# A change to a kernel

A Trainium2 kernel in raw Bass. Each change is traced through the code before it is run; then its result is given, and at the end why.

## The inputs

The reference program's inputs, by name, type and shape:

~~~text
x: float32 [4, 1024, 512]
cond_1024: float32 [4, 512]
itok_BxS_2_50255: int32 [4, 1024]
L0_cond_Wq1: float32 [512, 512]
L0_cond_bq1: float32 [512]
L0_cond_Wq2: float32 [512, 512]
L0_cond_bq2: float32 [512]
L0_cond_Wk1: float32 [512, 512]
L0_cond_bk1: float32 [512]
L0_cond_Wk2: float32 [512, 512]
L0_cond_bk2: float32 [512]
L0_cond_Wv: float32 [1024, 512]
L0_cond_bv: float32 [512]
L0_cond_alpha: float32 []
L1_cond_time_maa_k: float32 [512]
L1_cond_time_maa_r: float32 [512]
L1_cond_w_recept: float32 [512, 512]
L1_cond_w_key: float32 [16, 512, 1024]
L1_cond_w_value: float32 [16, 1024, 512]
~~~

## The kernel

This version passes the check below. Parts that the changes do not touch are left out, as marked.

~~~python
from contextlib import ExitStack
import concourse.bass as bass
from concourse import mybir
F32 = mybir.dt.float32
F32R = mybir.dt.float32r
I32 = mybir.dt.int32
U32 = mybir.dt.uint32
ACT = mybir.ActivationFunctionType
ALU = mybir.AluOpType
AX = mybir.AxisListType
P = 128
HASH_PRIME = 5099
MIN_CAPACITY = 4
def build(nc, A):
    B, S, D = A["x"].shape
    E, _, F = A["w_key"].shape
    N = B * S
    CAP = max(MIN_CAPACITY, N // E)
    DC = D // P
    J = S // P
    JH = J // 2
    SH = S // 2
    FC = F // P
    CT = CAP // P
    NT = B * J
# ... lines 26 to 30 left out
    assert (D, J, FC, CT, E) == (512, 8, 8, 2, 16)
# ... lines 32 to 39 left out
    with ExitStack() as ctx:
        def sem(name):
            return ctx.enter_context(nc.semaphore(name))
        def alloc(stack):
            return lambda name, shape, dt: stack.enter_context(nc.sbuf_tensor(name, shape, dt))
        sb = alloc(ctx)
        ident = sb("ident", [P, P], F32)
# ... lines 47 to 49 left out
        scat_idx = sb("scat_idx", [P, NT], I32)
        gath_idx = sb("gath_idx", [P, NT], I32)
        idx_now = sb("idx_now", [P, J], I32)
        dx = sb("dx", [P, D], F32)
        xk = sb("xk", [P, 2, D], F32)
        b_row = sb("b_row", [P, D], F32)
        x_before = sb("x_before", [P, D], F32)
        alpha = sb("alpha", [P, 1], F32)
        u_col = sb("u_col", [P, DC, 2], F32)
        neg_max = sb("neg_max", [P, J], F32)
        row_sum = sb("row_sum", [P, J], F32)
        row_inv = sb("row_inv", [P, J], F32)
        with ExitStack() as room:
            sbs = alloc(room)
            wq_raw = sbs("wq_raw", [P, DC, D], F32)
            wk_raw = sbs("wk_raw", [P, DC, D], F32)
            wv2_raw = sbs("wv2_raw", [P, DC, D], F32)
            wqT_hi = sbs("wqT_hi", [P, DC, D], F32R)
# ... lines 68 to 73 stand in the diff
            x_in = sba("x_in", [P, JH, D], F32)
            m_hi = sba("m_hi", [P, DC, D], F32R)
            m_lo = sba("m_lo", [P, DC, D], F32R)
            wv_hi = sba("wv_hi", [P, DC, D], F32R)
            wv_lo = sba("wv_lo", [P, DC, D], F32R)
            xT_hi = sba("xT_hi", [P, DC, S], F32R)
            xT_lo = sba("xT_lo", [P, DC, S], F32R)
# ... lines 81 to 86 stand in the diff
                sbs = alloc(inner)
                wv1_raw = sbs("wv1_raw", [P, DC, D], F32)
                upper = sbs("upper", [P, P], F32)
                ones = sbs("ones", [P, P], F32)
                cond4 = sbs("cond4", [B, D], F32)
                bq4 = sbs("bq4", [DC, P], F32)
                condT = sbs("condT", [P, DC, B], F32)
                bq_hi = sbs("bq_hi", [P, DC, 2], F32R)
                bq_lo = sbs("bq_lo", [P, DC, 2], F32R)
                bv4 = sbs("bv4", [B, D], F32)
                crow4 = sbs("crow4", [B, D], F32)
# ... lines 98 to 116 stand in the diff
        with ExitStack() as room:
            sbm = alloc(room)
            w_raw = sbm("w_raw", [P, RAW, 2 * D], F32)
            wu_hi = sbm("wu_hi", [P, UNITS, 2 * D], F32R)
            wu_lo = sbm("wu_lo", [P, UNITS, 2 * D], F32R)
            with ExitStack() as inner:
                sbf = alloc(inner)
                xrT_hi = sbf("xrT_hi", [P, 2, D], F32R)
                xrT_lo = sbf("xrT_lo", [P, 2, D], F32R)
            with ExitStack() as inner:
                wr_raw = alloc(inner)("wr_raw", [P, DC, D], F32)
            xe_hi = sbm("xe_hi", [P, DC, CAP], F32R)
            xe_lo = sbm("xe_lo", [P, DC, CAP], F32R)
            h_hi = sbm("h_hi", [P, FC, CAP], F32R)
            h_lo = sbm("h_lo", [P, FC, CAP], F32R)
            xrow = sbm("xrow", [P, CT, D], F32)
            with ExitStack() as inner:
                xr = alloc(inner)("xr", [P, 2, D], F32)
            relu = sbm("relu", [P, 2, CAP], F32)
            hsq = sbm("hsq", [P, 2, CAP], F32)
            y_out = sbm("y_out", [P, CT, D], F32)
            wrT_hi = sbm("wrT_hi", [P, DC, D], F32R)
            wrT_lo = sbm("wrT_lo", [P, DC, D], F32R)
            gate_early = sbm("gate_early", [P, 3, D], F32)
        with ExitStack() as room:
            sbf = alloc(room)
            y_got = sbf("y_got", [P, J, D], F32)
            res = sbf("res", [P, RES, D], F32)
            gate = sbf("gate", [P, J, D], F32)
# ... lines 146 to 154 stand in the diff
        ld_tok, ld_small, ld_x1, ld_brow, ld_wr, ld_before = (
            sem(n) for n in ("ld_tok", "ld_small", "ld_x1", "ld_brow", "ld_wr", "ld_before"))
        ld_raw = [sem(f"ld_raw{i}") for i in range(RAW)]
        ld_xrow = sem("ld_xrow")
        consts_ok, own_ok, tot_ok, earlier_done, index_ok = (
            sem(n) for n in ("consts_ok", "own_ok", "tot_ok", "earlier_done", "index_ok"))
        misc_done, misc_ok = sem("misc_done"), sem("misc_ok")
        mean_ok, wv_hi_ok, wv_lo_ok, crow_ok, crow_stored = (
# ... lines 163 to 168 stand in the diff
        shift_out, shift_in = sem("shift_out"), sem("shift_in")
        scattered = [sem(f"scattered{i}") for i in range(2)]
        t_done, t_hi, t_lo = sem("t_done"), sem("t_hi"), sem("t_lo")
        v_used, w_hi, w_lo = sem("v_used"), sem("w_hi"), sem("w_lo")
        h_done, relu_ok, h_hi_ok, h_lo_ok = sem("h_done"), sem("relu_ok"), sem("h_hi_ok"), sem("h_lo_ok")
        y_done, y_copied = sem("y_done"), sem("y_copied")
        y_stored = [sem(f"y_stored{i}") for i in range(CT)]
        xr_ok, g_t_done, g_t_hi, g_t_lo = sem("xr_ok"), sem("g_t_done"), sem("g_t_hi"), sem("g_t_lo")
        g_done, gate_ok, res_ok = sem("g_done"), sem("gate_ok"), sem("res_ok")
        y_here = [sem(f"y_here{i}") for i in range(J)]
        stored = [sem(f"stored{i}") for i in range(RES)]
        settled = sem("settled")
        dve_chain, pool_chain = sem("dve_chain"), sem("pool_chain")
        inv_ok, xr_sub, xr_mul = sem("inv_ok"), sem("xr_sub"), sem("xr_mul")
        vsum_step, xk_step, idx_copied, hsq_ok, scaled, scaled_pool = (
# ... lines 184 to 190 stand in the diff
            return OUT(b, 12 + i if i < 3 else 16 + i)
        def HI(b, k):
            return HI0 + 16 * b + k
        def W(e, u):
            return UNITS * e + u
        def MT(e, g):
            return DC + 2 * e + g
        def half(p):
            return 1 - p
# ... lines 200 to 205 stand in the diff
        def pool_scales(k):
            return k in POOL_SCALES
        def scaled_at(b, k):
            mine = [i for i in range(J) if pool_scales(i) == pool_scales(k)]
            return len(mine) * b + mine.index(k) + 1
        def gate_at(b, k):
            return gate_early[:, k, :] if isinstance(b, int) and b == 0 and k < EARLY else gate[:, k, :]
        def tile(b, j):
            return x1[:, bass.ds((b * J + j) * D, D)]
        def batch_of(view, b):
            return view[b] if isinstance(b, int) else view[bass.ds(b, 1)].rearrange("a p n -> (a p) n")
        block = ctx.enter_context(nc.Block())
        @block.sync
        def _(sp):
            x_in_flat = x_in[:].rearrange("p j d -> p (j d)")
            sp.dma_start(wq_raw[:], A["Wq2"].rearrange("(c p) e -> p c e", p=P)).then_inc(ld_wq, 16)
            sp.dma_start(wk_raw[:], A["Wk2"].rearrange("(c p) e -> p c e", p=P)).then_inc(ld_wk, 16)
            sp.dma_start(x_in_flat, x_v[0][:, half(0) * JH * D:(half(0) + 1) * JH * D]).then_inc(ld_x, 16)
            sp.dma_start(wv1_raw[:], A["Wv"][0:D, :].rearrange("(c p) e -> p c e", p=P)).then_inc(ld_wv1, 16)
            def load_half(b, p, after):
                h = half(p)
                sp.wait_ge(tr_done, after + 1)
                sp.dma_start(x_in_flat, batch_of(x_v, b)[:, h * JH * D:(h + 1) * JH * D]).then_inc(ld_x, 16)
            def load_residual(b):
                sp.dma_start(x1[:, bass.ds(b * J * D, J * D)], batch_of(x_v, b)).then_inc(ld_x1, 16)
            def load_row(b):
                sp.dma_start(b_row[:], crow_dram[bass.ds(b, 1), :].partition_broadcast(P)).then_inc(ld_brow, 16)
            load_half(0, 1, TR(0, 3))
            sp.dma_start(wv2_raw[:], A["Wv"][D:2 * D, :].rearrange("(c p) e -> p c e", p=P)).then_inc(ld_wv2, 16)
            sp.wait_ge(crow_ok, 1)
            sp.dma_start(crow_dram, crow4[:]).then_inc(crow_stored, 16)
            load_half(1, 0, TR(0, 7))
            sp.wait_ge(wv_lo_ok, 1)
            load_residual(0)
            sp.wait_ge(crow_stored, 16)
            load_row(0)
            sp.wait_ge(consts_ok, 1)
            sp.dma_start(xk_dram[0:N, :].rearrange("(p r) d -> p r d", p=P),
                         dx[:].unsqueeze(1).broadcast_to((P, N // P, D))).then_inc(zeroed, 16)
            def batch_loads(b, last):
                load_half(b, 1, TR(b, 3))
# ... lines 247 to 252 stand in the diff
            with sp.Fori(1, B - 1) as b:
                batch_loads(b, False)
            batch_loads(B - 1, True)
            def load_unit(e, u):
                if u < KU:
                    src = wkey_v[bass.ds(e, 1), :, :, u * CAP:(u + 1) * CAP].rearrange("a p c f -> (a p) c f")
                    dst = w_raw[:, u % RAW, :].rearrange("p (c f) -> p c f", c=DC)
                else:
                    v = 2 * (u - KU)
                    src = wval_v[bass.ds(e, 1), :, v:v + 2, :].rearrange("a p k d -> (a p) k d")
                    dst = w_raw[:, u % RAW, :].rearrange("p (k d) -> p k d", k=2)
                sp.dma_start(dst, src).then_inc(ld_raw[u % RAW], 16)
            def load_rows(e):
                sp.dma_start(xrow[:], xk_dram[bass.ds(e * CAP, CAP), :].rearrange("(t p) d -> p t d", p=P)
                             ).then_inc(ld_xrow, 16)
# ... lines 268 to 274 stand in the diff
            load_rows(0)
            def load_before(b):
                sp.dma_start(x_before[:], batch_of(shift_dram[:, 0:P, :], b)).then_inc(ld_before, 16)
            load_before(0)
            def expert_loads(e, first, last):
                for u in range(RAW if first else 0, UNITS):
                    sp.wait_ge(w_lo, W(e, u) - RAW + 1)
                    load_unit(e, u)
                if not last:
                    sp.wait_ge(t_done, MT(e, 1) + 1)
                    load_rows(e + 1)
            expert_loads(0, True, False)
            with sp.Fori(1, E - 1) as e:
                expert_loads(e, False, False)
            expert_loads(E - 1, False, True)
            def batch_results(b, ahead):
                for k in range(J):
                    j = gate_tile(b, k)
                    sp.wait_ge(res_ok, b * J + k + 1)
                    sp.dma_start(batch_of(out_v, b)[:, j * D:(j + 1) * D], res[:, k % RES, :]
                                 ).then_inc(stored[k % RES], 16)
                    if k == JH and ahead:
                        sp.wait_ge(xr_ok, (b + 1) * J + 1)
                        load_before(b + 2)
            sp.wait_ge(xr_ok, EARLY + 1)
            load_before(1)
            batch_results(0, True)
            with sp.Fori(1, B - 2) as b:
# ... lines 303 to 305 left out
            for q in stored:
                sp.wait_ge(q, 16 * NT // RES)
        @block.scalar
        def _(act):
            def hi(out, in_, done, bias=0.0, scale=1.0, func=ACT.Copy):
                nc.scalar.activation(out, in_, func, bias=bias, scale=scale).then_inc(done, 1)
            def tr_split(n, out):
                act.wait_ge(tr_done, n + 1)
                hi(out, tr_bank(n), tr_hi)
            act.dma_start(tok[:].rearrange("p (b j) -> p b j", b=B),
                          A["tok"].rearrange("b (p j) -> p b j", p=P)).then_inc(ld_tok, 16)
# ... lines 317 to 325 left out
            def x_split(b, p):
                h = half(p)
                for c in range(DC):
                    act.wait_ge(tr_done, TR(b, DC * p + c) + 1)
                    hi(xT_hi[:, c, h * SH:(h + 1) * SH], tr_bank(TR0 + DC * p + c), tr_hi)
            x_split(0, 0)
            act.wait_ge(misc_done, 1)
            for k in range(2):
                op = nc.scalar.activation(bq_hi[:, :, k], misc_ps[:, 0:DC], ACT.Copy)
            op.then_inc(misc_ok, 1)
            for k in range(DC):
                act.wait_ge(out_done, k + 1)
                hi(m_hi[:, k, :], out_bank(k), out_hi, scale=SCALE)
            def z_split(b, k0):
# ... lines 340 to 345 stand in the diff
                x_split(b, 1)
                if first:
                    act.wait_ge(crow_ok, 1)
                z_split(b, 0)
                if first:
                    act.wait_ge(ld_wv2, 16)
                    nc.scalar.activation(wv_hi[:].rearrange("p c n -> p (c n)"),
                                         wv2_raw[:].rearrange("p c n -> p (c n)"), ACT.Copy).then_inc(wv_hi_ok, 1)
                for i in range(J):
# ... lines 355 to 372 stand in the diff
            with act.Fori(1, B) as b:
                batch(b, False)
# ... lines 375 to 381 stand in the diff
                    elif u < UNITS - 1:
                        act.wait_ge(v_used, (KU - 1) * (e - 1) + u - KU + 1)
                    else:
                        act.wait_ge(y_done, CT * e)
                hi(wu_hi[:, u, :], w_raw[:, u % RAW, :], w_hi)
            def rows_split(e):
                for g in range(2):
                    act.wait_ge(t_done, MT(e, g) + 1)
                    hi(xe_hi[:, 2 * g:2 * g + 2, :].rearrange("p a n -> p (a n)"), ps[:, g, :], t_hi)
            def copy_y_half(e, t):
                act.wait_ge(y_done, CT * e + t + 1)
                act.wait_ge(y_stored[t], 16 * e)
                nc.scalar.activation(y_out[:, t, :], ps[:, 6 + t, :], ACT.Copy).then_inc(y_copied, 1)
            def copy_y(e):
                for t in range(CT):
                    copy_y_half(e, t)
            def hidden(e, first):
                for f in range(FC):
                    act.wait_ge(h_done, FC * e + f + 1)
                    if not (first and f < 2):
                        act.wait_ge(h_lo_ok, FC * e + f - 1)
                    nc.scalar.activation(relu[:, f % 2, :], ps[:, 2 + f % 4, 0:CAP], ACT.Relu).then_inc(relu_ok, 1)
                    act.wait_ge(relu_ok, FC * e + f + 1)
                    nc.scalar.activation(h_hi[:, f, :], relu[:, f % 2, :], ACT.Square).then_inc(h_hi_ok, 1)
                    if f % 2:
                        unit_split(e, KU + f // 2, first)
            def gate_split(n, k, first):
                act.wait_ge(g_t_done, n + 1)
                if not (first and k < 2):
                    act.wait_ge(g_done, n - 1)
                hi(xrT_hi[:, k % 2, :], ps[:, k % 2, :], g_t_hi)
            def sigmoid(b, k, first):
                n = b * J + k
                act.wait_ge(g_done, n + 1)
                if not first:
                    act.wait_ge(scaled_pool if pool_scales(k) else scaled, scaled_at(b - 1, k))
                nc.scalar.activation(gate_at(b, k), ps[:, 6 + k % 2, :], ACT.Sigmoid).then_inc(gate_ok, 1)
# ... lines 419 to 421 left out
            for g in range(DC):
                act.wait_ge(t_done, g + 1)
                hi(wrT_hi[:, g, :], ps[:, g % 2, :], t_hi)
# ... lines 425 to 431 left out
            with act.Fori(1, E) as e:
# ... lines 433 to 437 left out
            copy_y_half(E - 1, 0)
            gate_split(EARLY, EARLY, True)
            copy_y_half(E - 1, 1)
# ... lines 441 to 443 left out
            def gates(b, first):
                for k in range(J):
# ... lines 446 to 448 left out
                    else:
                        sigmoid(b - 1, J - 1, first)
# ... lines 451 to 455 left out
        def _(dve):
            chain = [0]
            def link(op):
                chain[0] += 1
                op.then_inc(dve_chain, 1)
                dve.wait_ge(dve_chain, chain[0])
            tt, ts, stt = nc.vector.tensor_tensor, nc.vector.tensor_scalar, nc.vector.scalar_tensor_tensor
            def lo(out, in_, hi_part, done):
                tt(out, in_, hi_part.bitcast(F32), ALU.subtract).then_inc(done, 1)
            for k in range(2 * DC):
                dve.wait_ge(tr_hi, k + 1)
                lo((wqT_lo, wkT_lo)[k // DC][:, k % DC, :], tr_bank(k), (wqT_hi, wkT_hi)[k // DC][:, k % DC, :], tr_lo)
            def x_split(b, p):
                h = half(p)
                for c in range(DC):
                    dve.wait_ge(tr_hi, TR(b, DC * p + c) + 1)
                    lo(xT_lo[:, c, h * SH:(h + 1) * SH], tr_bank(TR0 + DC * p + c),
                       xT_hi[:, c, h * SH:(h + 1) * SH], tr_lo)
            x_split(0, 0)
            dve.wait_ge(misc_ok, 1)
            for k in range(2):
                tt(bq_lo[:, :, k], misc_ps[:, 0:DC], bq_hi[:, :, k].bitcast(F32), ALU.subtract)
            nc.vector.tensor_copy(condT[:].rearrange("p c b -> p (c b)"), misc_ps[:, DC:DC + DC * B]
# ... lines 479 to 481 left out
            link(ts(rest[:], alpha[:], -1.0, 1.0, ALU.mult, ALU.add))
            ts(mean_w[:], mean_w[:], alpha[:], None, ALU.mult).then_inc(mean_ok, 1)
            dve.wait_ge(ld_tok, 16)
            link(ts(e_int[:], tok[:], E - 1, None, ALU.bitwise_and))
            link(ts(tok[:], e_int[:], float(HASH_PRIME % E), None, ALU.mult))
            link(ts(e_int[:], tok[:], E - 1, None, ALU.bitwise_and))
            link(nc.vector.tensor_copy(e_f[:], e_int[:]))
            oh = onehot[:].rearrange("p b j e -> p (b j) e")
            for e in range(E):
                op = ts(oh[:, :, e], e_f[:], float(e), None, ALU.is_equal)
            link(op)
            link(nc.vector.tensor_reduce(tot[:], onehot[:].rearrange("p b j e -> p b e j"), AX.X, ALU.add))
            link(nc.vector.memset(earlier[:], 0.0))
            for b in range(1, B - 1):
                link(tt(earlier[:, b, :], earlier[:, b - 1, :], tot[:, b - 1, :], ALU.add))
            tt(earlier[:, B - 1, :], earlier[:, B - 2, :], tot[:, B - 2, :], ALU.add).then_inc(tot_ok, 1)
            for k in range(DC):
                dve.wait_ge(out_hi, k + 1)
                stt(m_lo[:, k, :], out_bank(k), SCALE, m_hi[:, k, :].bitcast(F32), ALU.mult, ALU.subtract
                    ).then_inc(out_free, 1)
            dve.wait_ge(out_done, 5)
            ts(u_col[:].rearrange("p c k -> p (c k)"), out_bank(4)[:, 0:2 * DC], SCALE, None, ALU.mult
               ).then_inc(out_free, 1)
            dve.wait_ge(out_done, 6)
# ... lines 506 to 514 stand in the diff
                link(tt(rank_f, rank_f, onehot[:].rearrange("p b j e -> p (b j e)"), ALU.mult))
                link(nc.vector.tensor_reduce(pos[:], rank[:].rearrange("p b j e -> p (b j) e"), AX.X, ALU.add))
                link(ts(keep[:], pos[:], float(CAP), None, ALU.is_lt))
                link(stt(slot[:], e_f[:], float(CAP), pos[:], ALU.mult, ALU.add))
                dve.wait_ge(own_ok, 1)
                link(nc.vector.tensor_copy(own_f[:], own_i[:]))
                link(tt(diff[:], slot[:], own_f[:], ALU.subtract))
                link(tt(diff[:], diff[:], keep[:], ALU.mult))
                link(tt(scat_idx[:], diff[:], own_f[:], ALU.add))
                link(ts(diff[:], slot[:], float(-N), None, ALU.add))
                link(tt(diff[:], diff[:], keep[:], ALU.mult))
                ts(gath_idx[:], diff[:], float(N), None, ALU.add).then_inc(index_ok, 1)
            def pv_evacuate(b, i):
                dve.wait_ge(out_done, PV(b, i) + 1)
                dve.wait_ge(ld_x1, 16 * (b + 1))
                dve.wait_ge(inv_ok, b * J + i + 1)
                row = tile(b, query(i))
                stt(row, out_bank(PV(0, i)), row_inv[:, i:i + 1], row, ALU.mult, ALU.add
                    ).then_inc(out_free, 1)
            def z_split(b, k0, h0):
                for c in range(DC):
# ... lines 536 to 541 stand in the diff
                    pv_evacuate(b - 1, J - 1)
                x_split(b, 1)
                z_split(b, 0, 0)
                if first:
                    dve.wait_ge(wv_hi_ok, 1)
                    lo(wv_lo[:].rearrange("p c n -> p (c n)"), wv2_raw[:].rearrange("p c n -> p (c n)"),
                       wv_hi[:].rearrange("p c n -> p (c n)"), wv_lo_ok)
                for i in range(J):
# ... lines 550 to 572 stand in the diff
                        z_split(b, 15, 12)
            batch(0, True)
            with dve.Fori(1, B) as b:
                batch(b, False)
            def unit_split(e, u):
                dve.wait_ge(w_hi, W(e, u) + 1)
                lo(wu_lo[:, u, :], w_raw[:, u % RAW, :], wu_hi[:, u, :], w_lo)
            def rows_split(e):
                for g in range(2):
                    dve.wait_ge(t_hi, MT(e, g) + 1)
                    lo(xe_lo[:, 2 * g:2 * g + 2, :].rearrange("p a n -> p (a n)"), ps[:, g, :],
                       xe_hi[:, 2 * g:2 * g + 2, :].rearrange("p a n -> p (a n)"), t_lo)
            def shifted_rows(b, k, rows):
                n, j = b * J + k, gate_tile(b, k)
                if j == 0:
                    dve.wait_ge(ld_before, 16 * (b + 1))
                before = x_before[:] if j == 0 else tile(b, j - 1)
                row = rows[:, k % 2, :]
                tt(row, before, tile(b, j), ALU.subtract).then_inc(xr_sub, 1)
                dve.wait_ge(xr_sub, n + 1)
                tt(row, row, mr_row[:], ALU.mult).then_inc(xr_mul, 1)
                dve.wait_ge(xr_mul, n + 1)
                tt(row, row, tile(b, j), ALU.add).then_inc(xr_ok, 1)
# ... lines 596 to 602 stand in the diff
            pv_evacuate(B - 1, J - 1)
            for g in range(DC):
                dve.wait_ge(t_hi, g + 1)
                lo(wrT_lo[:, g, :], ps[:, g % 2, :], wrT_hi[:, g, :], t_lo)
            for k in range(EARLY):
                gate_split(k, k)
                if k + 2 < EARLY:
                    dve.wait_ge(g_t_done, k + 1)
                    shifted_rows(0, k + 2, xr_early)
            for u in range(KU):
                unit_split(0, u)
            rows_split(0)
            for u in range(KU, UNITS):
                unit_split(0, u)
            with dve.Fori(1, E) as e:
# ... lines 618 to 625 left out
            dve.wait_ge(h_lo_ok, FC * E)
            dve.wait_ge(x1_ok, NT)
# ... lines 628 to 651 left out
            gate_split(NT - 1, 1)
# ... lines 653 to 655 left out
        def _(pool):
            chain = [0]
            def link(op):
                chain[0] += 1
                op.then_inc(pool_chain, 1)
                pool.wait_ge(pool_chain, chain[0])
# ... lines 662 to 664 left out
            link(nc.gpsimd.memset(ident[:], 0.0))
            link(nc.gpsimd.affine_select(out=ident[:], in_=ident[:], compare_op=ALU.not_equal, fill=1.0, base=0,
                                         pattern=[[-1, P]], channel_multiplier=1))
            link(nc.gpsimd.memset(upper[:], 1.0))
            link(nc.gpsimd.affine_select(out=upper[:], in_=upper[:], compare_op=ALU.is_gt, fill=0.0, base=0,
                                         pattern=[[1, P]], channel_multiplier=-1))
            link(nc.gpsimd.memset(ones[:], 1.0))
            link(nc.gpsimd.memset(dx[:], 0.0))
            nc.gpsimd.memset(mean_w[:], -1.0 / S).then_inc(consts_ok, 1)
            nc.gpsimd.iota(own_i[:].rearrange("p (b j) -> p b j", b=B), [[S, B], [1, J]], base=N,
# ... lines 675 to 680 left out
            def x1_tile(b, i):
                pool.wait_ge(out_free, PV(b, i) + 1)
                pool.wait_ge(row_ok, b + 1)
# ... lines 684 to 702 left out
            def batch(b, first):
                if first:
                    pool.wait_ge(index_ok, 1)
# ... lines 706 to 710 left out
                if not first:
# ... lines 712 to 739 left out
            def hidden(e, first):
# ... lines 741 to 754 left out
            with pool.Fori(1, E) as e:
                store_y(e - 1)
                hidden(e, False)
            store_y(E - 1)
# ... lines 759 to 768 left out
            for q in scattered:
                pool.wait_ge(q, 16 * NT // 2)
            for q in y_stored:
                pool.wait_ge(q, 16 * E)
# ... lines 773 to 775 left out
            def batch_results(b, first, last):
                for k in range(J):
# ... lines 778 to 785 left out
                    if not (first and k < RES):
# ... lines 787 to 789 left out
                    if not last:
# ... lines 791 to 800 left out
            batch_results(B - 1, False, True)
        @block.tensor
        def _(pe):
            def mm3(out, l_hi, l_lo, r_hi, r_lo, start, stop):
                nc.tensor.matmul(out, l_hi, r_hi, start=start, stop=False)
                nc.tensor.matmul(out, l_hi, r_lo, start=False, stop=False)
                return nc.tensor.matmul(out, l_lo, r_hi, start=False, stop=stop)
            pe.wait_ge(consts_ok, 1)
            for k in range(2 * DC):
                if k % DC == 0:
                    pe.wait_ge((ld_wq, ld_wk)[k // DC], 16)
                if k >= 3:
                    pe.wait_ge(tr_lo, k - 2)
                raw = (wq_raw, wk_raw)[k // DC]
                for c in range(DC):
# ... lines 816 to 830 stand in the diff
                op = nc.tensor.transpose(misc_ps[:, DC + c * B:DC + (c + 1) * B], cond4[:, c * P:(c + 1) * P],
                                         ident[0:B, 0:B])
            op.then_inc(misc_done, 1)
            pe.wait_ge(tr_lo, TR0)
            for t in range(DC):
                if t >= 2:
                    pe.wait_ge(out_free, t - 1)
                for c in range(DC):
                    op = mm3(out_bank(t), wqT_hi[:, c, t * P:(t + 1) * P], wqT_lo[:, c, t * P:(t + 1) * P],
# ... lines 840 to 848 stand in the diff
            for t in range(DC):
                for c in range(DC):
                    op = mm3(out_bank(4)[:, 2 * t:2 * t + 2], wkT_hi[:, c, t * P:(t + 1) * P],
                             wkT_lo[:, c, t * P:(t + 1) * P], bq_hi[:, c, :], bq_lo[:, c, :], c == 0, c == DC - 1)
            op.then_inc(out_done, 1)
            pe.wait_ge(out_free, 4)
            pe.wait_ge(ld_wv1, 16)
            for c in range(DC):
                op = nc.tensor.matmul(out_bank(5)[0:B, :], condT[:, c, :], wv1_raw[:, c, :],
                                      start=(c == 0), stop=(c == DC - 1))
            op.then_inc(out_done, 1)
            def z_tiles(b, p):
                k0, h = 15 if p else 0, half(p)
                pe.wait_ge(tr_lo, TR(b, DC * (p + 1) - 1) + 1)
                for t in range(DC):
                    pe.wait_ge(out_free, OUT(b, k0 + t) - 1)
                    for c in range(DC):
                        op = mm3(out_bank(OUT0 + k0 + t), m_hi[:, c, t * P:(t + 1) * P], m_lo[:, c, t * P:(t + 1) * P],
                                 xT_hi[:, c, h * SH:(h + 1) * SH], xT_lo[:, c, h * SH:(h + 1) * SH],
                                 c == 0, c == DC - 1)
                    op.then_inc(out_done, 1)
            def v_tiles(b):
                for j in range(J):
                    pe.wait_ge(out_free, OUT(b, DC + j) - 1)
                    for c in range(DC):
                        op = mm3(out_bank(OUT0 + DC + j), xT_hi[:, c, j * P:(j + 1) * P], xT_lo[:, c, j * P:(j + 1) * P],
                                 wv_hi[:, c, :], wv_lo[:, c, :], c == 0, c == DC - 1)
                    op.then_inc(out_done, 1)
            def scores(b, i):
                q = (i % JH) * P
                for k in range(2):
                    for c in range(DC):
                        if i % JH == 0 and k == 0:
                            pe.wait_ge(out_free, OUT(b, (15 if i else 0) + c) + 1)
                        if i == 0 and k == 0 and c == 0:
                            pe.wait_ge(tr_lo, TR(b, 2 * DC - 1) + 1)
                        op = mm3(ps[:, k, :], z_hi[:, c, q:q + P], z_lo[:, c, q:q + P],
# ... lines 886 to 905 stand in the diff
                             j == 0, j == J - 1)
                op.then_inc(out_done, 1)
            def mean_row(b):
                pe.wait_ge(vsum_step, (2 * J - 1) * (b + 1))
                pe.wait_ge(mean_ok, 1)
# ... lines 911 to 931 stand in the diff
            with pe.Fori(1, B) as b:
                batch(b, False)
            values(B - 1, J - 1)
            pe.wait_ge(ld_wr, 16)
            pe.wait_ge(row_ok, B)
            for g in range(DC):
                if g >= 2:
                    pe.wait_ge(t_lo, g - 1)
                for c in range(DC):
                    op = nc.tensor.transpose(ps[:, g % 2, c * P:(c + 1) * P], wr_raw[:, c, g * P:(g + 1) * P], ident[:])
                op.then_inc(t_done, 1)
            def transpose_xr(n, k, rows, first):
                pe.wait_ge(xr_ok, n + 1)
                if not (first and k < 2):
                    pe.wait_ge(g_t_lo, n - 1)
                for c in range(DC):
                    op = nc.tensor.transpose(ps[:, k % 2, c * P:(c + 1) * P], rows[:, k % 2, c * P:(c + 1) * P],
                                             ident[:])
                op.then_inc(g_t_done, 1)
            def gate_product(n, k, first):
                pe.wait_ge(g_t_lo, n + 1)
                if not (first and k < 2):
                    pe.wait_ge(gate_ok, n - 1)
                for c in range(DC):
                    op = mm3(ps[:, 6 + k % 2, :], xrT_hi[:, k % 2, c * P:(c + 1) * P], xrT_lo[:, k % 2, c * P:(c + 1) * P],
                             wrT_hi[:, c, :], wrT_lo[:, c, :], c == 0, c == DC - 1)
                op.then_inc(g_done, 1)
            pe.wait_ge(out_free, PV(B - 1, J - 1) + 1)
# ... lines 960 to 965 left out
            def transpose_rows(e):
                pe.wait_ge(ld_xrow, 16 * (e + 1))
                for g in range(2):
                    pe.wait_ge(t_lo, MT(e, g) - 1)
                    for c in range(2):
                        for t in range(CT):
                            op = nc.tensor.transpose(ps[:, g, c * CAP + t * P:c * CAP + (t + 1) * P],
                                                     xrow[:, t, (2 * g + c) * P:(2 * g + c + 1) * P], ident[:])
                    op.then_inc(t_done, 1)
            def hidden(e, first):
                for f in range(FC):
# ... lines 977 to 979 left out
                    if not (first and f < 4):
                        pe.wait_ge(relu_ok, FC * e + f - 3)
                    for c in range(DC):
# ... lines 983 to 985 left out
                        op = mm3(ps[:, 2 + f % 4, 0:CAP], wu_hi[:, u, at:at + P], wu_lo[:, u, at:at + P],
                                 xe_hi[:, c, :], xe_lo[:, c, :], c == 0, c == DC - 1)
                    op.then_inc(h_done, 1)
            def expert_out_half(e, t):
                for f in range(FC):
# ... lines 991 to 996 left out
                    op = mm3(ps[:, 6 + t, :], h_hi[:, f, t * P:(t + 1) * P], h_lo[:, f, t * P:(t + 1) * P],
# ... lines 998 to 1008 left out
            with pe.Fori(1, E) as e:
# ... lines 1010 to 1013 left out
            expert_out_half(E - 1, 0)
            transpose_xr(EARLY, EARLY, xr, True)
            expert_out_half(E - 1, 1)
            pe.wait_ge(y_copied, CT * E)
            with pe.Fori(1, NT // 4) as q:
# ... lines 1019 to 1021 left out
            gate_product(NT - 1, 3, False)
_INS = {"x": "x", "cond": "cond_1024", "tok": "itok_BxS_2_50255", "Wq2": "L0_cond_Wq2", "bq2": "L0_cond_bq2",
# ... lines 1024 to 1041 left out
~~~

## The check

Each version is built for the chip and then run in the instruction-level simulator with its race detector on. The run must end, and the outputs must be finite and agree with the reference within bounds. A version can fail by a data race, a semaphore race, a deadlock, NaN or inf, wrong values, a read of memory that it has not written, or a refusal by the build. The simulator fills memory that was never written with NaN and refuses most reads of bytes that still belong to an earlier tile. The race detector takes semaphore waits and drains, with what follows from them, as order. Queue order serves between TensorE's matmuls and transposes, except in the row-tile case below; on another engine it does not order a compute instruction's write after an earlier compute instruction's read, whatever the distance. It also counts as data races, when nothing orders them, two engines on one PSUM bank and 32-partition quadrant, reads included; two matmuls from different row tiles of one tiling mode into one bank and quadrant; and two Pool instructions in which different Q7 cores both read or both write the same 16 partitions, the cores being counted from each operand's start partition. A wait on an engine's compute instruction covers its earlier compute instructions. Most reads of SBUF or PSUM bytes last written under another tensor's name are refused, padding included.

## Change 1, to the kernel above

~~~diff
--- before.py
+++ after.py
@@ -68,6 +68,19 @@
             wqT_lo = sbs("wqT_lo", [P, DC, D], F32R)
             wkT_hi = sbs("wkT_hi", [P, DC, D], F32R)
             wkT_lo = sbs("wkT_lo", [P, DC, D], F32R)
+            tok = sbs("tok", [P, NT], I32)
+            e_int = sbs("e_int", [P, NT], I32)
+            e_f = sbs("e_f", [P, NT], F32)
+            own_i = sbs("own_i", [P, NT], I32)
+            own_f = sbs("own_f", [P, NT], F32)
+            onehot = sbs("onehot", [P, B, J, E], F32)
+            rank = sbs("rank", [P, B, J, E], F32)
+            tot = sbs("tot", [P, B, E], F32)
+            earlier = sbs("earlier", [P, B, E], F32)
+            pos = sbs("pos", [P, NT], F32)
+            keep = sbs("keep", [P, NT], F32)
+            slot = sbs("slot", [P, NT], F32)
+            diff = sbs("diff", [P, NT], F32)
         x1 = sb("x1", [P, NT * D], F32)
         with ExitStack() as room:
             sba = alloc(room)
@@ -81,6 +94,7 @@
             z_hi = sba("z_hi", [P, DC, SH], F32R)
             z_lo = sba("z_lo", [P, DC, SH], F32R)
             prob = sba("prob", [P, S], F32)
+            prob_t = sba("prob_t", [P, S], F32)
             pT_hi = sba("pT_hi", [P, J, P], F32R)
             pT_lo = sba("pT_lo", [P, J, P], F32R)
             with ExitStack() as inner:
@@ -98,19 +112,6 @@
                 rest = sbs("rest", [P, 1], F32)
             v_hi = sba("v_hi", [P, J, D], F32R)
             v_lo = sba("v_lo", [P, J, D], F32R)
-            tok = sba("tok", [P, NT], I32)
-            e_int = sba("e_int", [P, NT], I32)
-            e_f = sba("e_f", [P, NT], F32)
-            own_i = sba("own_i", [P, NT], I32)
-            own_f = sba("own_f", [P, NT], F32)
-            onehot = sba("onehot", [P, B, J, E], F32)
-            rank = sba("rank", [P, B, J, E], F32)
-            tot = sba("tot", [P, B, E], F32)
-            earlier = sba("earlier", [P, B, E], F32)
-            pos = sba("pos", [P, NT], F32)
-            keep = sba("keep", [P, NT], F32)
-            slot = sba("slot", [P, NT], F32)
-            diff = sba("diff", [P, NT], F32)
         with ExitStack() as room:
             alloc(room)("below", [P, (RAW + 2 * UNITS) * 2 * D - 2 * D], F32)
             xr_early = alloc(room)("xr_early", [P, 2, D], F32)
@@ -146,9 +147,12 @@
         ps = ctx.enter_context(nc.psum_tensor("ps", [P, 8, 512], F32))
         score_ps = ps[:, 0:2, :].rearrange("p a n -> p (a n)")
         row_ps = ps[:, 5, :]
-        misc_ps = ps[:, 0, :]
+        misc_ps = ps[:, 2, :]
+        counts_ps = ps[:, 3, 0:B * E]
         def tr_bank(n):
-            return ps[:, 2 + n % 3, :]
+            return ps[:, 2 + n % 3 if n < TR0 else (0, 1, 4, 5)[(n - TR0) % 4], :]
+        def p_bank(g):
+            return ps[:, 2 + g, :]
         def out_bank(n):
             return ps[:, 6 + n % 2, :]
         ld_wq, ld_wk, ld_x, ld_wv2, ld_wv1 = (sem(n) for n in ("ld_wq", "ld_wk", "ld_x", "ld_wv2", "ld_wv1"))
@@ -163,6 +167,7 @@
             sem(n) for n in ("mean_ok", "wv_hi_ok", "wv_lo_ok", "crow_ok", "crow_stored"))
         zeroed, zero_row, cond_rows = sem("zeroed"), sem("zero_row"), sem("cond_rows")
         tr_done, tr_hi, tr_lo = sem("tr_done"), sem("tr_hi"), sem("tr_lo")
+        p_blocks, p_act, p_dve, p_hi, p_lo = (sem(n) for n in ("p_blocks", "p_act", "p_dve", "p_hi", "p_lo"))
         out_done, out_hi, out_free = sem("out_done"), sem("out_hi"), sem("out_free")
         s_done, max_done, exp_done = sem("s_done"), sem("max_done"), sem("exp_done")
         row_done, row_ok, x1_ok = sem("row_done"), sem("row_ok"), sem("x1_ok")
@@ -184,7 +189,7 @@
             sem(n) for n in ("vsum_step", "xk_step", "idx_copied", "hsq_ok", "scaled", "scaled_pool"))
         TR0, OUT0, HI0 = 8, 6, 4
         def TR(b, k):
-            return TR0 + (8 + 2 * J) * b + k
+            return TR0 + 2 * DC * b + k
         def OUT(b, k):
             return OUT0 + 24 * b + k
         def PV(b, i):
@@ -200,6 +205,9 @@
         def query(i):
             return (i + JH) % J
         POOL_SCALES = (3, 7)
+        def block_move(a, c):
+            return (ps[32 * c:32 * c + 32, 2:4, :].rearrange("p g (k a n) -> p (g k) a n", a=4, n=32)[:, :, a, :],
+                    prob_t[32 * a:32 * a + 32, :].rearrange("p (k c n) -> p k c n", c=4, n=32)[:, :, c, :])
         EARLY = 3
         def gate_tile(b, k):
             return k if not isinstance(b, int) or b else (1, 2, 3, 0, 4, 5, 6, 7)[k]
@@ -247,6 +255,8 @@
                 if not last:
                     load_half(b + 1, 0, TR(b, 7))
                 sp.wait_ge(ld_x1, 16 * b)
+                if last:
+                    sp.wait_ge(index_ok, 1)
                 load_residual(b)
                 sp.wait_ge(x1_ok, J * b)
                 load_row(b)
@@ -268,7 +278,7 @@
             sp.wait_ge(out_done, OUT(B - 1, 18) + 1)
             for u in range(RAW):
                 load_unit(0, u)
-            sp.wait_ge(tr_done, TR(B - 1, 23) + 1)
+            sp.wait_ge(s_done, B * J)
             sp.dma_start(wr_raw[:], A["w_recept"].rearrange("(c p) d -> p c d", p=P)).then_inc(ld_wr, 16)
             for q in scattered:
                 sp.wait_ge(q, 16 * NT // 2)
@@ -340,6 +350,11 @@
                 for c in range(DC):
                     act.wait_ge(out_done, OUT(b, k0 + c) + 1)
                     hi(z_hi[:, c, :], out_bank(OUT0 + k0 + c), out_hi, bias=u_col[:, c, 0:1], func=ACT.Identity)
+            def p_move(j):
+                out, in_ = block_move(j % 4, j // 4)
+                op = nc.scalar.activation(out, in_, ACT.Copy)
+                if j == J - 1:
+                    op.then_inc(p_act, 1)
             def batch(b, first):
                 if not first:
                     x_split(b, 0)
@@ -355,18 +370,26 @@
                     act.wait_ge(max_done, b * J + i + 1)
                     nc.scalar.activation(prob[:], score_ps, ACT.Exp, bias=neg_max[:, i:i + 1],
                                          accum_out=row_sum[:, i:i + 1]).then_inc(exp_done, 1)
+                    if not (first and i == 0):
+                        act.wait_ge(p_lo, 2 * (b * J + i))
+                    act.wait_ge(p_blocks, b * J + i + 1)
                     if i == 0:
                         for j in range(J):
+                            p_move(j)
                             act.wait_ge(out_done, OUT(b, DC + j) + 1)
                             if j == 0:
                                 act.wait_ge(vsum_step, (2 * J - 1) * b)
                                 if first:
                                     act.wait_ge(crow_stored, 16)
                             hi(v_hi[:, j, :], out_bank(OUT0 + DC + j), out_hi)
+                    else:
+                        for j in range(J):
+                            p_move(j)
+                        act.wait_ge(out_done, PV(b, i - 1) + 1)
+                    act.wait_ge(p_act, b * J + i + 1)
+                    act.wait_ge(p_dve, b * J + i + 1)
                     for g in range(2):
-                        act.wait_ge(tr_done, TR(b, 8 + 2 * i + g) + 1)
-                        hi(pT_hi[:, JH * g:JH * (g + 1), :].rearrange("p a n -> p (a n)"),
-                           tr_bank(TR0 + 8 + 2 * i + g), tr_hi)
+                        hi(pT_hi[:, JH * g:JH * (g + 1), :].rearrange("p a n -> p (a n)"), p_bank(g), p_hi)
                     if i == JH - 1:
                         z_split(b, 15)
             batch(0, True)
@@ -375,7 +398,7 @@
             def unit_split(e, u, first):
                 act.wait_ge(ld_raw[u % RAW], 16 * (2 * e + u // RAW + 1))
                 if first:
-                    act.wait_ge(tr_done, TR(B - 1, 23) + 1)
+                    act.wait_ge(s_done, B * J)
                 else:
                     if u < KU:
                         act.wait_ge(h_done, FC * (e - 1) + 2 * u + 2)
@@ -506,9 +529,9 @@
             tt(crow4[:], out_bank(5)[0:B, :], bv4[:], ALU.add).then_inc(out_free, 1)
             dve.wait_ge(out_free, 6)
             ts(crow4[:], crow4[:], rest[0:B, :], None, ALU.mult).then_inc(crow_ok, 1)
+            dve.wait_ge(earlier_done, 1)
+            link(nc.vector.tensor_copy(rank[:, :, 0, :], counts_ps.rearrange("p (b e) -> p b e", b=B)))
             def token_slots():
-                dve.wait_ge(earlier_done, 1)
-                link(nc.vector.tensor_copy(rank[:, :, 0, :], row_ps[:, 0:B * E].rearrange("p (b e) -> p b e", b=B)))
                 for j in range(1, J):
                     link(tt(rank[:, :, j, :], rank[:, :, j - 1, :], onehot[:, :, j - 1, :], ALU.add))
                 rank_f = rank[:].rearrange("p b j e -> p (b j e)")
@@ -536,6 +559,10 @@
                     dve.wait_ge(out_hi, HI(b, h0 + c) + 1)
                     stt(z_lo[:, c, :], out_bank(OUT0 + k0 + c), u_col[:, c, 0:1], z_hi[:, c, :].bitcast(F32),
                         ALU.add, ALU.subtract).then_inc(out_free, 1)
+            def p_move(j):
+                op = nc.vector.tensor_copy(*block_move(j % 4, 2 + j // 4))
+                if j == J - 1:
+                    op.then_inc(p_dve, 1)
             def batch(b, first):
                 if not first:
                     x_split(b, 0)
@@ -550,23 +577,27 @@
                     dve.wait_ge(s_done, b * J + i + 1)
                     nc.vector.tensor_reduce(neg_max[:, i:i + 1], score_ps, AX.X, ALU.max, negate=True
                                             ).then_inc(max_done, 1)
-                    if i == 0:
-                        for j in range(J):
+                    dve.wait_ge(exp_done, b * J + i + 1)
+                    if not (first and i == 0):
+                        dve.wait_ge(p_act, b * J + i)
+                    nc.vector.transpose(prob_t[:], prob[:]).then_inc(p_blocks, 1)
+                    nc.vector.reciprocal(row_inv[:, i:i + 1], row_sum[:, i:i + 1]).then_inc(inv_ok, 1)
+                    dve.wait_ge(p_blocks, b * J + i + 1)
+                    for j in range(J):
+                        p_move(j)
+                        if i == 0:
                             dve.wait_ge(out_hi, HI(b, DC + j) + 1)
                             lo(v_lo[:, j, :], out_bank(OUT0 + DC + j), v_hi[:, j, :], out_free)
-                    else:
+                    if i:
                         pv_evacuate(b, i - 1)
+                    for g in range(2):
+                        dve.wait_ge(p_hi, 2 * (b * J + i) + g + 1)
+                        lo(pT_lo[:, JH * g:JH * (g + 1), :].rearrange("p a n -> p (a n)"), p_bank(g),
+                           pT_hi[:, JH * g:JH * (g + 1), :].rearrange("p a n -> p (a n)"), p_lo)
                     if i == 3:
                         dve.wait_ge(row_done, b + 1)
                         dve.wait_ge(ld_brow, 16 * (b + 1))
                         tt(b_row[:], row_ps, b_row[:], ALU.add).then_inc(row_ok, 1)
-                    dve.wait_ge(exp_done, b * J + i + 1)
-                    nc.vector.reciprocal(row_inv[:, i:i + 1], row_sum[:, i:i + 1]).then_inc(inv_ok, 1)
-                    for g in range(2):
-                        dve.wait_ge(tr_hi, TR(b, 8 + 2 * i + g) + 1)
-                        lo(pT_lo[:, JH * g:JH * (g + 1), :].rearrange("p a n -> p (a n)"),
-                           tr_bank(TR0 + 8 + 2 * i + g),
-                           pT_hi[:, JH * g:JH * (g + 1), :].rearrange("p a n -> p (a n)"), tr_lo)
                     if first and i == 0:
                         token_slots()
                     if i == JH - 1:
@@ -596,7 +627,7 @@
             def gate_split(n, k):
                 dve.wait_ge(g_t_hi, n + 1)
                 lo(xrT_lo[:, k % 2, :], ps[:, k % 2, :], xrT_hi[:, k % 2, :], g_t_lo)
-            dve.wait_ge(tr_done, TR(B - 1, 23) + 1)
+            dve.wait_ge(s_done, B * J)
             dve.wait_ge(x1_ok, J)
             shifted_rows(0, 0, xr_early)
             shifted_rows(0, 1, xr_early)
@@ -816,15 +847,18 @@
                     op = nc.tensor.transpose(tr_bank(k)[:, c * P:(c + 1) * P],
                                              raw[:, c, (k % DC) * P:(k % DC + 1) * P], ident[:])
                 op.then_inc(tr_done, 1)
-            def transpose_x(b, p):
+            def transpose_x(b, p, first):
                 pe.wait_ge(ld_x, 16 * (2 * b + p + 1))
                 for c in range(DC):
-                    pe.wait_ge(tr_lo, TR(b, DC * p + c) - 2)
+                    if c == 0 and p == 0 and not first:
+                        pe.wait_ge(exp_done, b * J)
+                        pe.wait_ge(row_ok, b)
+                    pe.wait_ge(tr_lo, TR(b, DC * p + c) - 3)
                     for t in range(JH):
                         op = nc.tensor.transpose(tr_bank(TR0 + DC * p + c)[:, t * P:(t + 1) * P],
                                                  x_in[:, t, c * P:(c + 1) * P], ident[:])
                     op.then_inc(tr_done, 1)
-            transpose_x(0, 0)
+            transpose_x(0, 0, True)
             pe.wait_ge(ld_small, 16 * 6)
             nc.tensor.transpose(misc_ps[:, 0:DC], bq4[:], ident[0:DC, 0:DC])
             for c in range(DC):
@@ -840,9 +874,8 @@
                              wkT_hi[:, c, :], wkT_lo[:, c, :], c == 0, c == DC - 1)
                 op.then_inc(out_done, 1)
             pe.wait_ge(tot_ok, 1)
-            counts = row_ps[:, 0:B * E]
-            nc.tensor.matmul(counts, upper[:], tot[:].rearrange("p b e -> p (b e)"), start=True, stop=False)
-            nc.tensor.matmul(counts, ones[:], earlier[:].rearrange("p b e -> p (b e)"), start=False, stop=True
+            nc.tensor.matmul(counts_ps, upper[:], tot[:].rearrange("p b e -> p (b e)"), start=True, stop=False)
+            nc.tensor.matmul(counts_ps, ones[:], earlier[:].rearrange("p b e -> p (b e)"), start=False, stop=True
                              ).then_inc(earlier_done, 1)
             pe.wait_ge(misc_ok, 2)
             pe.wait_ge(out_free, 3)
@@ -886,20 +919,11 @@
                                  xT_hi[:, c, k * SH:(k + 1) * SH], xT_lo[:, c, k * SH:(k + 1) * SH],
                                  c == 0, c == DC - 1)
                 op.then_inc(s_done, 1)
-            def transpose_p(b, i):
-                pe.wait_ge(exp_done, b * J + i + 1)
-                for g in range(2):
-                    pe.wait_ge(tr_lo, TR(b, 8 + 2 * i + g) - 2)
-                    for t in range(JH):
-                        k = JH * g + t
-                        op = nc.tensor.transpose(tr_bank(TR0 + 8 + 2 * i + g)[:, t * P:(t + 1) * P],
-                                                 prob[:, k * P:(k + 1) * P], ident[:])
-                    op.then_inc(tr_done, 1)
             def values(b, i):
                 pe.wait_ge(out_free, PV(b, i) - 1)
                 for j in range(J):
                     if j % JH == 0:
-                        pe.wait_ge(tr_lo, TR(b, 8 + 2 * i + j // JH) + 1)
+                        pe.wait_ge(p_lo, 2 * (b * J + i) + j // JH + 1)
                     if i == 0 and j == 0:
                         pe.wait_ge(out_free, OUT(b, 2 * DC + JH - 1) + 1)
                     op = mm3(out_bank(PV(0, i)), pT_hi[:, j, :], pT_lo[:, j, :], v_hi[:, j, :], v_lo[:, j, :],
@@ -911,21 +935,19 @@
                 nc.tensor.matmul(row_ps, mean_w[:], dx[:], start=True, stop=True).then_inc(row_done, 1)
             def batch(b, first):
                 if not first:
-                    transpose_x(b, 0)
+                    transpose_x(b, 0, first)
                     values(b - 1, J - 1)
-                transpose_x(b, 1)
+                transpose_x(b, 1, first)
                 z_tiles(b, 0)
                 scores(b, 0)
                 if first:
                     pe.wait_ge(wv_lo_ok, 1)
                 v_tiles(b)
-                transpose_p(b, 0)
                 for i in range(1, J):
                     scores(b, i)
                     values(b, i - 1)
                     if i == 3:
                         mean_row(b)
-                    transpose_p(b, i)
                     if i == JH - 1:
                         z_tiles(b, 1)
             batch(0, True)
~~~

### Trace

1. The hunks, in order.
- Room 1: thirteen token buffers move beside `wkT_lo`; they leave the attention room.
- Attention room: `prob_t` added, [P, S] F32, 4 KiB.
- PSUM: `misc_ps` moves to bank 2, `counts_ps` is bank 3, x transposes use banks (0, 1, 4, 5), `p_bank` is banks 2 and 3.
- Semaphores `p_blocks, p_act, p_dve, p_hi, p_lo`; `TR` becomes 8 per batch; `block_move` is new.
- SP: `index_ok` before the last residual load; the `wr_raw` load waits on `s_done`.
- ACT: `p_move`, then high parts from `p_bank`; `unit_split` waits on `s_done`.
- DVE: counts copied before the batches; 32×32 transpose, `p_move`, low parts, new order inside the tile loop; `s_done` before `shifted_rows`.
- PE: `transpose_x` gains waits, `transpose_p` and its calls go, `values` waits on `p_lo`.

2. Token buffers. `(D, J, FC, CT, E) == (512, 8, 8, 2, 16)` gives CAP = 256, N = 4096, B = 4, NT = 32. Room 1 holds seven 8 KiB tensors, 57344 bytes. The token buffers add 9 × 128 + 2 × 2048 + 2 × 256 = 5760, so they end at 63104. `x1` takes 65536 bytes from the same start if the closed room is reused, and batch 3's slice starts at 49152. Can `load_residual(3)` overwrite live token data? SP now waits `index_ok`, raised by the last DVE op of `token_slots`; the PE reads of `tot` and `earlier` precede it through `earlier_done`. That closes.

3. Attention offsets. `ld_raw ... 16 * (2 * e + u // RAW + 1)` with eight units means RAW = 4. Relative to the end of `x1`: `z_hi` 72–80 KiB, `z_lo` 80–88, `prob` 88–92, `prob_t` 92–96, `pT_hi` 96–100, `pT_lo` 100–104, `v_hi` from 104. `wu_lo` ends at 80, `xr_early` is 76–80, `wr_raw` 80–88. Is `s_done` at B*J enough for them? They lie on `xT` and `z`, whose last PE reader is the last score product, so it is.

4. Early PSUM banks. `transpose_x(0, 0)` waits `tr_lo` at 5, 6, 7, 8. Bank 4 (c = 2) was last used by k = 5, freed at 6. `misc_ps` in bank 2 follows the wait for 8, which frees k = 6. `counts_ps` in bank 3 follows `tr_lo` ≥ TR0 = 8. DVE copies the counts before its first `p_blocks`, on which ACT's first `p_move` waits. These close.

5. `block_move` meaning and legality. The Trainium skill's Vector page says the DVE transpose works on independent 32×32 blocks, so `prob_t[32a+p, 128k+32c+n]` is `prob[32a+n, 128k+32c+p]`. It goes to partition 32c+p, column 128k+32a+n, which is the full transpose. Both operands are [32, 8, 32], and the PSUM writes are 4-byte.

6. Do ACT and DVE collide in banks 2 and 3? ACT uses c = 0, 1, quadrants 0 and 1; DVE uses c = 2, 3, quadrants 2 and 3. The skill's PSUM page keeps different quadrants of one bank apart. ACT's whole-bank reads wait for both `p_act` and `p_dve`; DVE reads bank 2 + g only after `p_hi` for g.

7. Reuse of banks 2 and 3 and `prob_t`. ACT's next moves wait `p_lo` ≥ 2n. DVE's next moves wait the next `p_blocks`, whose transpose follows the low-part reads in DVE's queue, so the wait covers them. `prob_t` is rewritten after `p_act` ≥ n, and DVE's own reads are covered by `p_dve` through ACT's `p_hi`. `prob` is rewritten by ACT only after `p_blocks`. `pT_hi` waits `out_done` at PV(b, i−1)+1. All closed.

8. The removed `transpose_p`. It held `pe.wait_ge(exp_done, b * J + i + 1)`. Besides protecting `prob`, that wait came before the next `scores`, which writes banks 0 and 1. Who now keeps `scores(b, i)` off `score_ps` while DVE's max and ACT's Exp read tile i−1? `scores` is printed in full: it waits `out_free` only when `i % JH == 0`, and `tr_lo` only when i = 0. It has no `exp_done`.

9. Trip i = 1, batch 0. `scores(0, 1)` follows `v_tiles`. Its j = 7 waits `out_free` ≥ OUT(0, 11) − 1, which needs several v tiles freed; DVE frees those only after `exp_done` ≥ 1. So tile 0 has been read. This trip closes by a chain.

10. Trip i = 2, batch 0. PE's order is `scores(0, 1)`, `values(0, 0)`, `scores(0, 2)`. `values(0, 0)` waits `out_free` ≥ PV(0, 0) − 1 and ≥ OUT(0, 11) + 1, and `p_lo` ≥ 1, then 2. All these come from DVE's trip i = 0. `scores(0, 2)` adds no wait. DVE's max for tile 1 waits `s_done` ≥ 2 and comes later still: after `p_lo` = 2 DVE first runs `token_slots()`, a string of linked ops. ACT's Exp for tile 1 then waits `max_done` ≥ 2.

11. Could another edge delay `scores(0, 2)` until Exp of tile 1? `values(0, 1)`, whose `p_lo` ≥ 3 would imply it, is issued after `scores(0, 2)`. `mean_row` and `z_tiles(b, 1)` come at i = 3. So matmuls with start=True write banks 0 and 1 with no order against `tensor_reduce(neg_max..., score_ps)` and `activation(prob[:], score_ps, ACT.Exp...)`. Trip i = 3 has the same gap: `values(b, 1)` shows only tile 1 finished, not tile 2. At i = 4 the wait on the second z half, freed at the end of DVE's trip 3, does cover it.

12. Remaining places. `transpose_x` for a later batch does wait `exp_done` ≥ b*J and `row_ok` ≥ b, so banks 0, 1 and 5 are safe there. No waiting cycle appears: PE reaches `values(i−1)` without needing anything from tile i, and ACT and DVE need only `out_done` of that product.

13. Forecast. The unordered PE write to `score_ps` at i = 2 of batch 0 against the DVE and ACT reads of tile 1 is missing its order on every schedule. Overwritten scores would also spoil values, but the race detector should meet the conflict first. The one smaller doubt is the build's acceptance of the fp32 [128, 1024] block transpose, whose dtype limits the Trainium skill does not say.

Verdict before the run: it fails with a data race (chance of passing: 4 in 100).

### Result

The version failed with a data race.

~~~text
PsumBankConflict: PSUM bank conflict (core 0): DVE READ(ps) and the earlier PE WRITE(ps) both use PSUM bank 0, partitions 0-31, and nothing orders them: the earlier instruction is PE instruction #393 and engine DVE is only synchronized with PE instructions through #363.
Prior Instruction I-4128 :  PE Matmult out=[dt.float32@ps_set:[[4096, 128], [1, 512]]] in=[dt.float32r@xT_hi_set+1024:[[4096, 128], [1, 512]], dt.float32r@z_lo_set+768:[[2048, 128], [1, 128]]] start_tensor_calc=False stop_tensor_calc=False tile_size=(128, 128) tile_position=(0, 0) 
Current Instruction I-1425 : DVE TensorReduce wait:S[s_done]>=2 out=[dt.float32@neg_max_set+1:[[8, 128], [1, 1]]] in=[dt.float32@ps_set:[[4096, 128], [1, 1024]]] op=AluOpType.max axis=AxisListType.X negate=True  update:S[max_done]++1
  F
~~~

## Trying a fix

Steps 8, 10 and 11 found this: the Matmult of `scores(0, 2)` meets TensorReduce at `s_done` >= 2 in bank 0, with DVE ordered only through PE #363, not #393. `scores` must wait for the previous tile's `exp_done`, which also covers its max.

~~~diff
--- before.py
+++ after.py
@@ -909,4 +909,6 @@
                     op.then_inc(out_done, 1)
             def scores(b, i):
+                if i:
+                    pe.wait_ge(exp_done, b * J + i)
                 q = (i % JH) * P
                 for k in range(2):
~~~

Exp of tile i-1 waits `max_done`, so the new wait puts both readers of `score_ps` before the next product; tile 0 of a later batch has the wait in `transpose_x`. No cycle arises, since Exp of tile i-1 needs only `scores(b, i - 1)` and earlier products. Left are the fp32 block transpose, not yet shown to give right values, and users of the renumbered counts in left-out lines. Chance of passing: 83 in 100.

The patched version passed the check.

The run confirms that the wait closes the race, with no deadlock; the patched version was not run on a chip. It cures the fault: the overlap that it forbids, of a score product with the previous tile's max and Exp, is the race itself. At i = 1 and i = 4 other waits already covered it. "needs only" is false: before tile 4's max, DVE also waits `ld_brow`. The forecast's users of the counts in left-out lines are a guess.

## Why change 1 failed

By the check's rule, which the PSUM page bears out, two engines may not use one PSUM bank and quadrant unordered. Before the change, the `exp_done` wait in `transpose_p` stood between one `scores` and the next. Between `p_lo` 2 and tile 1's max, DVE still runs `token_slots()`. A chip could go wrong too: scores overwritten before they are read and, on overlap, `PSUM_COLLISION`.

The trace in hindsight. Steps 8 to 11 decided it, and they hold; step 10 named the very pair of accesses that the check stopped on.

Step 12 is false in "ACT and DVE need only `out_done` of that product". DVE also waits `s_done` in every trip and `row_done` at i = 3, and ACT waits further `out_done` values, such as the v tiles at i = 0. Those signals come from PE work that does not wait on them in turn, and the patched version ran without a deadlock.

Step 13's doubt about the block transpose is settled for the build and the simulator by the patched version's pass. The chip is not settled by that.

To carry over. When a change removes or moves a block that holds waits, list those waits and check what else each one ordered, here the next score product writing the PSUM banks that the max and Exp still read.
